# A change to a kernel

A Trainium2 kernel in raw Bass. Each change is traced through the code before it is run; then its result is given, and at the end why.

## The inputs

From the reference program:

~~~python
kernel_name = 'mk_conv_seq_d4_conv_nhwc384_r4_611aa4'
~~~

The reference program's inputs, by name, type and shape:

~~~text
x: float32 [4, 32, 32, 96]
L0_conv_sin: float32 [32, 32, 8]
L0_conv_cos: float32 [32, 32, 8]
L0_conv_mask: float32 [12, 1024, 1024]
L0_conv_pos_w: float32 [3, 3, 1, 96]
L0_conv_pos_b: float32 [96]
L0_conv_ln1_g: float32 [96]
L0_conv_ln1_b: float32 [96]
L0_conv_q_w: float32 [96, 96]
L0_conv_q_b: float32 [96]
L0_conv_k_w: float32 [96, 96]
L0_conv_k_b: float32 [96]
L0_conv_v_w: float32 [96, 96]
L0_conv_v_b: float32 [96]
L0_conv_lepe_w: float32 [5, 5, 1, 96]
L0_conv_lepe_b: float32 [96]
L0_conv_out_w: float32 [96, 96]
L0_conv_out_b: float32 [96]
L0_conv_ln2_g: float32 [96]
L0_conv_ln2_b: float32 [96]
L0_conv_fc1_w: float32 [96, 384]
L0_conv_fc1_b: float32 [384]
L0_conv_fc2_w: float32 [384, 96]
L0_conv_fc2_b: float32 [96]
L0_conv_dw_w: float32 [3, 3, 1, 384]
L0_conv_dw_b: float32 [384]
L1_conv_ln_g: float32 [96]
L1_conv_ln_b: float32 [96]
L1_conv_w_in: float32 [384, 96]
L1_conv_w_out: float32 [96, 192]
L1_conv_f_wih_fw: float32 [288, 192]
L1_conv_f_whh_fw: float32 [288, 96]
L1_conv_f_bih_fw: float32 [288]
L1_conv_f_bhh_fw: float32 [288]
L1_conv_f_wih_rv: float32 [288, 192]
L1_conv_f_whh_rv: float32 [288, 96]
L1_conv_f_bih_rv: float32 [288]
L1_conv_f_bhh_rv: float32 [288]
L1_conv_b_wih_fw: float32 [288, 192]
L1_conv_b_whh_fw: float32 [288, 96]
L1_conv_b_bih_fw: float32 [288]
L1_conv_b_bhh_fw: float32 [288]
L1_conv_b_wih_rv: float32 [288, 192]
L1_conv_b_whh_rv: float32 [288, 96]
L1_conv_b_bih_rv: float32 [288]
L1_conv_b_bhh_rv: float32 [288]
L2_conv_n1_g: float32 [96]
L2_conv_n1_b: float32 [96]
L2_conv_w_in: float32 [96, 192]
L2_conv_b_in: float32 [192]
L2_conv_k_conv: float32 [3, 3, 1, 192]
L2_conv_on_g: float32 [192]
L2_conv_on_b: float32 [192]
L2_conv_w_out: float32 [192, 96]
L2_conv_b_out: float32 [96]
L2_conv_n2_g: float32 [96]
L2_conv_n2_b: float32 [96]
L2_conv_w1: float32 [96, 384]
L2_conv_b1: float32 [384]
L2_conv_w2: float32 [384, 96]
L2_conv_b2: float32 [96]
L3_conv_n1_g: float32 [96]
L3_conv_n1_b: float32 [96]
L3_conv_w_in: float32 [96, 192]
L3_conv_b_in: float32 [192]
L3_conv_k_conv: float32 [3, 3, 1, 192]
L3_conv_on_g: float32 [192]
L3_conv_on_b: float32 [192]
L3_conv_w_out: float32 [192, 96]
L3_conv_b_out: float32 [96]
L3_conv_n2_g: float32 [96]
L3_conv_n2_b: float32 [96]
L3_conv_w1: float32 [96, 384]
L3_conv_b1: float32 [384]
L3_conv_w2: float32 [384, 96]
L3_conv_b2: float32 [96]
~~~

## The kernel

This version passes the check below. Parts that the changes do not touch are left out, as marked.

~~~python
import concourse.bass as bass
from concourse import mybir
from concourse.alu_op_type import AluOpType as ALU
from contextlib import ExitStack, contextmanager
F = mybir.dt.float32
BF = mybir.dt.bfloat16
H16 = mybir.dt.float16
ACT = mybir.ActivationFunctionType
AX = mybir.AxisListType
NB = 4
HH = 32
L = HH * HH
N = NB * L
C = 96
# ... lines 15 to 18 left out
BANK = 512
# ... lines 20 to 23 left out
def semaphore(nc, name):
# ... lines 25 to 32 left out
def load(nc, tag, pairs):
    recycle(nc)
    with semaphore(nc, f"{tag}_sp_loaded") as sp_loaded, semaphore(nc, f"{tag}_act_loaded") as act_loaded, \
# ... lines 36 to 62 left out
def layernorm(nc, tag, srcs, dsts, gains, biases, means, eps):
# ... lines 64 to 66 left out
    with ExitStack() as ctx:
# ... lines 68 to 70 left out
        inverse = ctx.enter_context(nc.sbuf_tensor(f"{tag}_inverse", [C, BANK], F))
        mean = [ctx.enter_context(nc.psum_tensor(f"{tag}_mean{i}", [C, L], F)) for i in range(2)]
        var = ctx.enter_context(nc.psum_tensor(f"{tag}_var", [tiles, BANK], F))
# ... lines 74 to 81 left out
        def _(pe):
            for b in range(NB + 1):
                if b < NB:
                    if b >= 2:
                        pe.wait_ge(centered, n * (b - 1))
                    for k in range(2):
                        for h in range(n):
                            mm = pe.matmul(mean[b % 2][:, k * BANK:(k + 1) * BANK], average,
                                           srcs[h][:, b * L + k * BANK:b * L + (k + 1) * BANK],
                                           start=(h == 0), stop=(h == n - 1))
                    mm.then_inc(mean_ok, 1)
                if b >= 1:
                    pe.wait_ge(squared, n * b)
                    for k in range(2):
                        j = (b - 1) * 2 + k
                        for h in range(n):
                            mm = pe.matmul(var[:, :], collect[:, j, :],
                                           squares[h][:, (b - 1) % 2, k * BANK:(k + 1) * BANK],
                                           start=(j == 0 and h == 0), stop=(j == tiles - 1 and h == n - 1))
                    mm.then_inc(squares_used, 1)
            pe.wait_ge(inv_ok, 1)
            for b in range(NB):
                pe.wait_ge(centered, n * NB) if b < 2 else pe.wait_ge(scaled, n * (b - 1))
                for k in range(2):
                    mm = pe.matmul(mean[b % 2][:, k * BANK:(k + 1) * BANK], spread[:, 2 * b + k, :], inverse[:, :],
                                   start=True, stop=True)
                mm.then_inc(spread_ok, 1)
# ... lines 109 to 138 left out
def project(nc, tag, sources, weight, tiles, rows, finish, engine):
    ring = 4
    with ExitStack() as ctx:
        product = [ctx.enter_context(nc.psum_tensor(f"{tag}_product{k}", [128, L], F)) for k in range(ring)]
# ... lines 143 to 147 left out
        def _(pe):
            for i, (b, m) in enumerate(work):
                if i >= ring:
                    pe.wait_ge(taken, i - ring + 1)
                for k in range(2):
                    for s, source in enumerate(sources):
                        mm = pe.matmul(product[i % ring][0:rows, k * BANK:(k + 1) * BANK], weight(s, m),
                                       source[:, b * L + k * BANK:b * L + (k + 1) * BANK],
                                       start=(s == 0), stop=(s == len(sources) - 1))
                mm.then_inc(ready, 1)
# ... lines 158 to 165 left out
def depthwise(nc, tag, jobs, size, on_tensor, batch=tuple(range(NB))):
# ... lines 167 to 171 left out
    with ExitStack() as ctx:
        sem = lambda name: ctx.enter_context(semaphore(nc, f"{tag}_{name}"))
        tap_done, ident_ok, diag_ok, summed, taken = map(sem, ("tap_done", "ident", "diag", "summed", "taken"))
        ident = ctx.enter_context(nc.sbuf_tensor(f"{tag}_ident", [P, P], F))
        diag = {k: ctx.enter_context(nc.sbuf_tensor(f"{tag}_diag{k}", [P, T_, P], F)) for k in diag_jobs}
        out_ps = [ctx.enter_context(nc.psum_tensor(f"{tag}_sum{i}", [P, BANK], F)) for i in range(8)]
# ... lines 178 to 187 left out
        def _(act):
            act.wait_ge(ident_ok, 2)
            for k in diag_jobs:
                for tap in range(T_):
                    act.activation(diag[k][:, tap, :], ident[:, :], ACT.Identity,
                                   scale=jobs[k][1][:, tap:tap + 1]).then_inc(diag_ok, 1)
# ... lines 194 to 200 left out
        def _(pe):
            for i, (k, b, half) in enumerate(shared):
# ... lines 203 to 210 left out
                for tap in range(T_):
                    dy, dx = tap // size, tap % size
                    mm = pe.matmul(out_ps[i % 8][:, :], diag[k][:, tap, :],
                                   padded[:, b, y0 + dy:y0 + dy + HALF, dx:dx + HH],
                                   start=(tap == 0 and addend is None), stop=(tap == T_ - 1))
                mm.then_inc(summed, 1)
# ... lines 217 to 249 left out
T = 16
NC = L // T
UNROLL = 4
GC = 2 * NB
# ... lines 254 to 278 left out
def gru_weights(nc, ctx, wih_d, whh_d):
# ... lines 280 to 286 left out
    with ExitStack() as c:
        negated = c.enter_context(nc.sbuf_tensor("g_negated", [C + 2, 1], F))
        tmp = lambda n, s, d=F: c.enter_context(nc.sbuf_tensor("g_" + n, s, d))
# ... lines 290 to 293 left out
        power, scale = tmp("power", [C + 2, 1], I32), tmp("scale", [C + 2, 1], I32)
        load(nc, "g", [(wih[0][:, :, :], wih_d[0:C]), (wih[1][:, :, :], wih_d[C:2 * C + 2]), (whh[:, :, :], whh_d)])
        clear(nc, "g", [wi[:, :, :, :, C:128], wp[:, :, :, C:128]])
        with ExitStack() as c2:
            in_row, everywhere = (c2.enter_context(nc.psum_tensor(f"g_{n}", s, F))
# ... lines 299 to 324 left out
            def _(ve):
# ... lines 326 to 335 left out
                ve.tensor_scalar(scale[:, :], power[:, :], -1.0, (254 + 14) * E23, ALU.mult,
# ... lines 337 to 341 left out
                by = scale[:, :].bitcast(F)
# ... lines 343 to 349 left out
                for k in range(2):
                    gates = of_gate(wih[k][:, :, :])
                    for g, factor in ((0, by), (1, negated[:, :]), (2, by)):
                        ve.tensor_scalar(gates[:, :, g, :], gates[:, :, g, :], factor[0:K[k]], None, ALU.mult)
                ve.wait_ge(high, 1)
                ve.tensor_tensor(wp[:, 1, :, 0:C], whole, wp[:, 0, :, 0:C], ALU.subtract)
        split_bf16(nc, "g_wi", [(wih[k][:, :, :], rests[k][:, :, :], [wi[0:K[k], k, p, :, 0:C] for p in range(3)])
                                for k in range(2)])
    return wi, wp, unscale
def gru_phase(nc, inner, Y, wi, wp, unscale):
    with ExitStack() as c:
        def sb(n, s, d=F): return c.enter_context(nc.sbuf_tensor("g_" + n, s, d))
        def sem(n): return c.enter_context(semaphore(nc, "g_" + n))
        hp = [sb(f"hp{u}", [97, GC, 2], H16) for u in range(2)]
        gates = [sb(f"gates{u}", [C, GC, 6]) for u in range(2)]
        tn = [sb(f"tn{u}", [C, GC, 3]) for u in range(2)]
        e1 = [sb(f"e1{u}", [C, GC, 2]) for u in range(2)]
        hs = [sb(f"hs{u}", [C, 2, GC, 2]) for u in range(2)]
        zr_bank = {(u, k): c.enter_context(nc.psum_tensor(f"g_zr{u}{k}", [128, 2, 2, NB, 2 * T], F))
                   for u in range(2) for k in range(2)}
        n_bank = {(u, k): c.enter_context(nc.psum_tensor(f"g_n{u}{k}", [128, 4, 2 * NB, T], F))
                  for u in range(2) for k in range(2)}
        init, seen = sem("init"), sem("seen")
        pair = lambda n: [sem(f"{n}{u}") for u in range(2)]
        h1_ok, h2_ok, zr_mm, n_and_gates, pre, n_and_zh, h_ok, y_ok = map(
            pair, ("h1", "h2", "zr_mm", "n_and_gates", "pre", "n_and_zh", "h", "y"))
        block = c.enter_context(nc.Block())
        flat = lambda t: t.rearrange("p c e -> p (c e)")
        n_terms = {uk: t[:, 0:3].rearrange("p a c t -> p (a c) t").rearrange("p (c e) t -> p c e t", e=3)
                   for uk, t in n_bank.items()}
        column = lambda u, t: t if u == 0 else T - 1 - t
        def projections(pe, chunk, k, items):
            for d, g, half, i in items:
                u, K, (px, pw) = d // 2, (96, 98)[half], PRODUCTS[i]
                at = T + chunk * T if u == 0 else L - chunk * T
                o = n_terms[u, k][:, (d % 2) * NB:(d % 2 + 1) * NB, 2, :] if g == 2 else \
                    zr_bank[u, k][:, 1 - g, d % 2, :, 0:T]
                x = inner[0:K, half, px, :, bass.ds(at, T)]
                first = d % 2 == 0 and half == 0 and g != 1 and i == 0
                pe.matmul(o, wi[0:K, half, pw, d * NG + g, :], x, start=first, stop=False, skip_group_check=True)
        items = [(d, g, half, i) for d in range(ND) for g in range(NG) for half in range(2)
                 for i in range(len(PRODUCTS))]
        @block.tensor
        def _(pe):
            pe.wait_ge(init, 4)
            projections(pe, 0, 0, items)
            with pe.Fori(0, NC // UNROLL) as i:
                for kk in range(UNROLL):
                    k = kk % 2
                    for t in range(T):
                        s = (i * UNROLL + kk) * T + t
                        for u in range(2):
                            at = column(u, t)
                            for e, ok, parts in ((1, h1_ok, 2), (0, h2_ok, 1)):
                                pe.wait_ge(ok[u], s + 1)
                                for g in range(2):
                                    for d in range(2):
                                        for part in range(parts):
                                            mm = pe.matmul(zr_bank[u, k][:, 1 - g, d, :, at],
                                                           wp[0:97, part, (2 * u + d) * NG + g, :],
                                                           hp[u][0:97, d * NB:(d + 1) * NB, e], start=False,
                                                           stop=(e == 0), skip_group_check=True)
                            mm.then_inc(zr_mm[u], 1)
                            for d in range(2):
                                for part in range(2):
                                    mm = pe.matmul(n_terms[u, k][:, d * NB:(d + 1) * NB, 0:2, at],
                                                   wp[0:97, part, (2 * u + d) * NG + 2, :],
                                                   hp[u][0:97, d * NB:(d + 1) * NB, :],
                                                   start=False, stop=(part == 1), skip_group_check=True)
                            mm.then_inc(n_and_gates[u], 1)
                            q = 2 * t + u
                            projections(pe, i * UNROLL + kk + 1, 1 - k,
                                        items[q * len(items) // (2 * T):(q + 1) * len(items) // (2 * T)])
        @block.vector
        def _(ve):
            for u in range(2):
                ve.memset(gates[u][:, :, :], 0.0).then_inc(init, 1)
                ve.wait_ge(init, 2 * u + 1)
                ve.memset(gates[u][:, :, 2:3], 1.0)
                ve.memset(hp[u][0:96, :, :], 0.0)
                ve.memset(hp[u][96:97, :, 1], 1.0)
                ve.memset(hp[u][96:97, :, 0], 0.0)
                ve.memset(hs[u][:, :, :, :], 0.0).then_inc(init, 1)
            ve.wait_ge(init, 4)
            for u in range(2):
                ve.sem_inc(h1_ok[u], 1)
                ve.sem_inc(h2_ok[u], 1)
                ve.sem_inc(y_ok[u], 1)
            def before_n(u, k, t, s):
                ve.wait_ge(n_and_gates[u], 2 * s + 2)
                ve.tensor_tensor_scan(flat(tn[u][:, :, :]), flat(gates[u][:, :, 0:6:2]),
                                      flat(n_terms[u, k][0:C, :, :, column(u, t)]),
                                      0.0, ALU.mult, ALU.add).then_inc(pre[u], 1)
            def z_times_h(u, t, s):
                ve.wait_ge(y_ok[u], s + 1)
                ve.scalar_tensor_tensor(e1[u][:, :, 1], gates[u][:, :, 3], -1.0, hs[u][:, 1 - t % 2, :, 1],
                                        ALU.add, ALU.mult).then_inc(n_and_zh[u], 1)
            def new_h(u, t, s):
                ve.wait_ge(n_and_zh[u], 2 * s + 2)
                keep = flat(gates[u][:, :, 0:6:3])
                ve.tensor_tensor_scan(flat(hp[u][0:C]), keep, flat(e1[u][:, :, :]), 0.0, ALU.mult,
                                      ALU.subtract).then_inc(h1_ok[u], 1)
                ve.tensor_tensor_scan(flat(hs[u][:, t % 2]), keep, flat(e1[u][:, :, :]), 0.0, ALU.mult,
                                      ALU.subtract).then_inc(h_ok[u], 1)
            def low_part(u, t, s):
                ve.wait_ge(h_ok[u], s + 1)
                ve.tensor_tensor(hp[u][0:C, :, 0], hs[u][:, t % 2, :, 1], hp[u][0:C, :, 1],
                                 ALU.subtract).then_inc(h2_ok[u], 1)
            with ve.Fori(0, NC // UNROLL) as i:
                for kk in range(UNROLL):
                    k = kk % 2
                    for t in range(T):
                        s = (i * UNROLL + kk) * T + t
# ... lines 463 to 467 left out
                        z_times_h(1, t, s)
                        new_h(1, t, s)
                        low_part(1, t, s)
        @block.scalar
        def _(act):
            to_gate, to_tanh = act.alloc_register("g_to_gate"), act.alloc_register("g_to_tanh")
            act.reg_load(to_gate, unscale[0:1, 0:1].bitcast(mybir.dt.int32))
            act.reg_load(to_tanh, unscale[0:1, 1:2].bitcast(mybir.dt.int32))
            act.preload_act_table(ACT.Sigmoid)
            with act.Fori(0, NC // UNROLL) as i:
                for kk in range(UNROLL):
                    k = kk % 2
                    for t in range(T):
                        s = (i * UNROLL + kk) * T + t
                        for u in range(2):
                            zr = zr_bank[u, k][0:C, :, :, :, column(u, t)].rearrange("p g d b -> p g (d b)")
                            act.wait_ge(zr_mm[u], s + 1)
                            act.activation(gates[u][:, :, 3:5].rearrange("p c g -> p g c"), zr, ACT.Sigmoid,
                                           scale=to_gate).then_inc(n_and_gates[u], 1)
                            act.wait_ge(pre[u], s + 1)
                            act.activation(e1[u][:, :, 0], tn[u][:, :, 2], ACT.Tanh,
                                           scale=to_tanh).then_inc(n_and_zh[u], 1)
        @block.gpsimd
        def _(po):
            yv = Y[:, :, :].rearrange("p d (b t) -> p d b t", b=NB)
            with po.Fori(0, NC // UNROLL) as i:
                for kk in range(UNROLL):
                    k = kk % 2
                    for t in range(T):
                        s = (i * UNROLL + kk) * T + t
                        for u in range(2):
                            po.wait_ge(h_ok[u], s + 1)
                            if u:
                                po.sem_inc(seen, 1)
                            h = hs[u][:, t % 2, :, 1].rearrange("p (d b) -> p d b", d=2)
                            token = s if u == 0 else L - 1 - s
                            po.tensor_copy(yv[:, 2 * u:2 * u + 2, :, bass.ds(token, 1)],
                                           h.unsqueeze(3)).then_inc(y_ok[u], 1)
KR = 96
GROUPS_PER_HEAD = 2 * NB
CHUNKS_PER_HEAD = 4 * GROUPS_PER_HEAD
LAG = 2
BESIDE = (0, 1, 2, 3)
OTHER_TAPS = [tap for tap in range(25) if tap != 12]
def attention(nc, mask, q_rows, k_rows, v_tokens, o_parts, vpad, lepe, lepe_w):
    with ExitStack() as ctx:
        sb = lambda name, shape, dt=F: ctx.enter_context(nc.sbuf_tensor("a_" + name, shape, dt))
        sem = lambda name: ctx.enter_context(semaphore(nc, "a_" + name))
        masks = [[sb(f"mask{i}{c}", [128, L]) for c in range(4)] for i in range(2)]
        qs = [sb(f"q{i}", [KR, BANK], BF) for i in range(2)]
        ks = [sb(f"k{i}", [KR, L], BF) for i in range(2)]
        vs = [sb(f"v{i}", [128, 8, 32]) for i in range(2)]
# ... lines 520 to 527 left out
        scores = [ctx.enter_context(nc.psum_tensor(f"a_scores{i}", [128, L], F)) for i in range(2)]
        turned = [ctx.enter_context(nc.psum_tensor(f"a_turned{i}", [128, 4, 128], F)) for i in range(3)]
        o_ps = ctx.enter_context(nc.psum_tensor("a_o", [128, BANK], F))
# ... lines 531 to 550 left out
        def _(sp):
            sp.wait_ge(cleared, 4)
            def body(h, first, last):
                for half in range(2):
                    for b in range(NB):
                        p = b % 2
                        g = h * GROUPS_PER_HEAD + half * NB + b
                        if not (first and half == 0 and b < 2):
# ... lines 559 to 563 left out
                        if not (first and half == 0 and b < 3):
# ... lines 565 to 583 left out
        def _(po):
# ... lines 585 to 608 left out
            def body(h, first, last):
                for half in range(2):
                    for b in range(NB):
                        g = h * GROUPS_PER_HEAD + half * NB + b
                        if not (first and half == 0 and b < 2):
# ... lines 614 to 616 left out
                        po.sem_inc(v_may, 1)
                        po.wait_ge(convolved, done(g))
                        po.tensor_copy(vs[b % 2][:, :, 0:8], head).then_inc(v_ok, 1)
                        if b == 1 and not (half == 0 and first) and not (last and half == 1):
# ... lines 621 to 637 left out
        def _(pe):
            pe.wait_ge(cleared, 8)
            pe.wait_ge(ident_ok, 2)
            def score(n, c, p, g, cc, guard):
# ... lines 642 to 645 left out
                for k in range(2):
                    mm = pe.matmul(scores[n_par(cc)][:, k * BANK:(k + 1) * BANK], qs[p][:, c * 128:(c + 1) * 128],
                                   ks[p][:, k * BANK:(k + 1) * BANK], start=True, stop=True)
                mm.then_inc(scored, 1)
            def n_par(m):
                return m % 2
            def values(g, p, part, guard):
# ... lines 653 to 658 left out
                for j in range(4):
                    kt = 4 * part + j
                    mm = pe.matmul(o_ps[32 * j:32 * j + 32, :], vs[p][:, kt, :], probs_t[p][:, kt, :],
                                   start=(part == 0), stop=(part == 1), tile_position=(0, 32 * j))
                if part == 1:
                    mm.then_inc(o_done, 1)
            def turn(n, m, fresh0, fresh1):
                pe.wait_ge(expd, n + 1)
                for half, fresh, banks in ((0, fresh0, 2), (1, fresh1, 1)):
                    if not fresh:
                        pe.wait_ge(copied[half], n - banks + 1)
                    for k in range(4):
                        kt = half * 4 + k
                        mm = pe.transpose(turned_bank(half, m)[:, k, :], probs[m % 2][:, kt * 128:(kt + 1) * 128],
                                          ident[:, :])
                    mm.then_inc(turned_ok[half], 1)
            def body(h, first, last):
                for m, gi, c in chunk_steps():
                    n = h * CHUNKS_PER_HEAD + m
                    g = h * GROUPS_PER_HEAD + gi
                    if first and m == 0:
                        score(0, 0, 0, 0, 0, False)
                    if not (last and m == CHUNKS_PER_HEAD - 1):
                        ga = gi + (c == 3)
                        score(n + 1, (c + 1) % 4, ga % 2, h * GROUPS_PER_HEAD + ga, m + 1, not (first and m < 1))
                    if not (first and m == 0):
                        turn(n - 1, (m - 1) % CHUNKS_PER_HEAD, first and m < 3, first and m < 2)
                    if c == 2 and not (first and gi == 0):
                        values(g - 1, (gi - 1) % 2, 0, not (first and gi < 2))
                    if c == 0 and not (first and gi < 2):
# ... lines 689 to 695 left out
        def copy_turned(eng, half, n, m, g, gi, first):
            eng.wait_ge(turned_ok[half], n + 1)
            if m % 4 == 0 and not (first and gi < 2):
# ... lines 699 to 706 left out
        def _(ve):
            def body(h, first, last):
                for m, gi, c in chunk_steps():
# ... lines 710 to 715 left out
                    if not (first and m < 4):
                        ve.wait_ge(expd, n - 3)
                    ve.sem_inc(max_may, 1)
                    ve.tensor_tensor_reduce(out=negated[m % 4][:, :], in0=scores[m % 2][:, :],
                                            in1=masks[half][c][:, :], scale=-1.0, scalar=3.0e38, op0=ALU.add,
                                            op1=ALU.min, accum_out=negmax[m % 4][:, :]).then_inc(maxed, 1)
                    if not (first and m < LAG):
                        copy_turned(ve, 0, n - LAG, (m - LAG) % CHUNKS_PER_HEAD,
                                    h * GROUPS_PER_HEAD + (m - LAG) // 4, ((m - LAG) // 4) % GROUPS_PER_HEAD, first)
# ... lines 725 to 729 left out
        def _(act):
# ... lines 731 to 735 left out
            def body(h, first, last):
                for m, gi, c in chunk_steps():
# ... lines 738 to 740 left out
                    if not (first and m < 2):
                        act.wait_ge(turned_ok[1], n - 1)
                    act.activation(probs[m % 2][:, :], negated[m % 4][:, :], ACT.Exp, bias=negmax[m % 4][:, :],
                                   scale=-1.0).then_inc(expd, 1)
# ... lines 745 to 754 left out
def bass_program(nc, d):
# ... lines 756 to 759 left out
    with ExitStack() as ctx:
# ... lines 761 to 763 left out
        average = {w: ctx.enter_context(nc.sbuf_tensor(f"average{w}", [C, C], F)) for w in (C, 2 * C)}
        collect = {w: ctx.enter_context(nc.sbuf_tensor(f"collect{w}", [C, 8, 8], F)) for w in (C, 2 * C)}
        spread = ctx.enter_context(nc.sbuf_tensor("spread", [C, 8, C], F))
        with semaphore(nc, "zeroed") as zeroed, nc.Block() as block:
# ... lines 768 to 799 left out
def packed_vectors(nc, ctx, d):
    out, pairs = {}, []
    for table, names, rows in (("channel_vectors", CHANNEL_VECTORS, C), ("hidden_vectors", HIDDEN_VECTORS, 128)):
        t = ctx.enter_context(nc.sbuf_tensor(table, [rows, sum(tiles for _, tiles in names)], F))
        at = 0
# ... lines 805 to 817 left out
def mlp(nc, tag, x, xn, w):
    recycle(nc)
    conv = "taps" in w
    with ExitStack() as ctx:
# ... lines 822 to 832 left out
        if conv:
            with semaphore(nc, f"{tag}_centre") as centre, nc.Block() as block:
                @block.vector
                def _(ve):
                    ve.tensor_scalar(w["taps"][:, :, 4], w["taps"][:, :, 4], 1.0, None, ALU.add).then_inc(centre, 1)
# ... lines 838 to 842 left out
def retention_block(nc, d, x, v, vector_pairs, mean96, eps6, q_rows, k_rows, o_parts):
    with ExitStack() as outer:
        lepe = outer.enter_context(nc.sbuf_tensor("r_lepe", [C, N], F))
        lepe_w = outer.enter_context(nc.sbuf_tensor("r_lepe_w", [C, 25], F))
# ... lines 847 to 851 left out
        with ExitStack() as ctx:
# ... lines 853 to 876 left out
            with semaphore(nc, "r_signed") as signed, nc.Block() as block:
# ... lines 878 to 941 left out
            with ExitStack() as c2:
                tokens = [c2.enter_context(nc.psum_tensor(f"r_tokens{i}", [128, 4, 128], F)) for i in range(2)]
                made, taken = c2.enter_context(semaphore(nc, "r_vt_made")), c2.enter_context(
                    semaphore(nc, "r_vt_taken"))
                block = c2.enter_context(nc.Block())
                @block.tensor
                def _(pe):
                    for i in range(N // BANK):
                        if i >= 2:
                            pe.wait_ge(taken, i - 1)
                        for k in range(4):
                            t = i * BANK + k * 128
                            mm = pe.matmul(tokens[i % 2][:, k, 0:C], xn[:, t:t + 128], vw[:, :], start=True,
                                           stop=True)
                        mm.then_inc(made, 1)
                @block.scalar
                def _(act):
# ... lines 959 to 962 left out
                    for b in BESIDE:
                        act.activation(lepe[:, cols(b)].rearrange("c (y x) -> c y x", y=HH),
                                       vpad[:, b, 2:2 + HH, 2:2 + HH], ACT.Identity, bias=v["L0_lepe_b"][:, :],
                                       scale=lepe_w[:, 12:13])
# ... lines 967 to 972 left out
        with ExitStack() as ctx:
# ... lines 974 to 979 left out
            inverse = [ctx.enter_context(nc.psum_tensor(f"o_inverse{i}", [C, L], F)) for i in range(2)]
# ... lines 981 to 1009 left out
            def _(pe):
                pe.wait_ge(head_ok, 3)
                pe.wait_ge(inv_ok, 1)
                for b in range(NB):
                    if b >= 2:
                        pe.wait_ge(normed, b - 1)
                    for half in range(2):
                        mm = pe.matmul(inverse[b % 2][:, half * BANK:(half + 1) * BANK], head[:, b, :],
                                       norm[:, 0, half, :], start=True, stop=True)
                    mm.then_inc(spread_ok, 1)
# ... lines 1020 to 1040 left out
        with ExitStack() as ctx:
            xn = ctx.enter_context(nc.sbuf_tensor("o_xn", [C, N], F))
# ... lines 1043 to 1049 left out
def gru_block(nc, d, x, v, mean96, eps5):
    with ExitStack() as outer:
        z = outer.enter_context(nc.sbuf_tensor("s_z", [C, 2, N], F))
        with ExitStack() as mid:
            y = mid.enter_context(nc.sbuf_tensor("s_y", [C, ND, N], F))
            with ExitStack() as ctx:
                wi, wp, unscale = gru_weights(nc, ctx, d["L1_wih"], d["L1_whh"])
                inner = ctx.enter_context(nc.sbuf_tensor("s_inner", [C + 2, 2, 3, NB, L + 2 * T], BF))
                with ExitStack() as c2:
# ... lines 1059 to 1061 left out
                    with semaphore(nc, "s_cleared") as cleared, nc.Block() as block:
# ... lines 1063 to 1081 left out
            with ExitStack() as ctx:
# ... lines 1083 to 1085 left out
                pair = ((0, 3), (2, 1))
# ... lines 1087 to 1102 left out
        w_out = outer.enter_context(nc.sbuf_tensor("s_w_out", [C, 2, C], F))
# ... lines 1104 to 1108 left out
TURNS = 8
# ... lines 1110 to 1117 left out
    w.update(raw=raw, w_in=sb("w_in_g", [C, 2 * C]), w_out=sb("w_out_g", [C, 2, C + 1]), w1=sb("w1_g", [C, FFN]),
             w2=sb("w2", [128, FT, C + 1]), taps=sb("taps", [C, 2, TAPS]), in_bias=sb("in_bias", [C, 2]),
             plain=sb("plain", [C, 2]), bias=sb("bias", [C + 1, 2]), up_bias=sb("up_bias", [128, FT]))
# ... lines 1121 to 1126 left out
def ema_prepare(nc, ctx, layers):
    recycle(nc)
    sb = lambda name, shape, dt=F: ctx.enter_context(nc.sbuf_tensor("e_" + name, shape, dt))
    centre, uncentre, ident = sb("centre", [C, C + 1]), sb("uncentre", [C + 1, C]), sb("ident", [128, 128])
# ... lines 1131 to 1133 left out
    with ExitStack() as c:
        tmp = lambda name, shape, dt=F: c.enter_context(nc.sbuf_tensor("e_" + name, shape, dt))
# ... lines 1136 to 1138 left out
        folded = c.enter_context(nc.psum_tensor("e_folded", [128, 2, 6], F))
        centred = c.enter_context(nc.psum_tensor("e_centred", [C + 1, 2, 2], F))
# ... lines 1141 to 1145 left out
        def _(po):
            po.memset(ident[:, :], 0.0).then_inc(filled, 1)
            po.memset(decay[:, :], 0.6).then_inc(filled, 1)
            po.memset(centre[:, 0:C], -1.0 / C).then_inc(filled, 1)
# ... lines 1150 to 1170 left out
        def _(act):
# ... lines 1172 to 1177 left out
            act.activation(spread[:, :, :], chosen[:, :].unsqueeze(2).broadcast_to([128, TURNS, 128]), ACT.Copy)
        @block.tensor
        def _(pe):
            for i, w in enumerate(layers):
                raw, to = w["raw"], folded[:, i, :]
                for f in range(FT):
                    pe.matmul(to[:, 3 + f:4 + f], raw["w1"][:, f * 128:(f + 1) * 128], w["n2_b"],
                              start=(i == 0 and f == 0), stop=True, skip_group_check=True)
                for m in range(2):
                    pe.matmul(to[0:C, m:m + 1], raw["w_in"][:, m * C:(m + 1) * C], w["n1_b"], start=False, stop=True,
                              skip_group_check=True)
                for s in range(2):
                    mm = pe.matmul(to[0:C, 2:3], raw["w_out"][:, s, :], w["on_b"][:, s:s + 1], start=False,
                                   stop=(s == 1), skip_group_check=True)
            mm.then_inc(bias_ok, 1)
            pe.wait_ge(set_up, 2)
            pe.wait_ge(plain_ok, 4)
            for i, w in enumerate(layers):
                mm = pe.matmul(centred[:, i, :], centre[:, :], w["plain"][:, :], start=(i == 0), stop=True,
                               skip_group_check=True)
            mm.then_inc(centred_ok, 1)
# ... lines 1199 to 1243 left out
    return centre, uncentre, ident, along_rows, along_columns, collect, spread, eps
def ema_layers(nc, layers, x, out, matrices):
    recycle(nc)
    centre, uncentre, ident, along_rows, along_columns, collect, spread, eps = matrices
# ... lines 1248 to 1250 left out
    bank = lambda h: slice(h * BANK, (h + 1) * BANK)
    R = C + 1
    with ExitStack() as c:
        sb = lambda name, shape, dt=F: c.enter_context(nc.sbuf_tensor("e_" + name, shape, dt))
        sem = lambda name: c.enter_context(semaphore(nc, "e_" + name))
        res = sb("res", [R, N])
        f_squares, m_squares, e_squares = sb("f_squares", [C, L]), sb("m_squares", [C, L]), sb("e_squares", [C, 2, L])
# ... lines 1258 to 1265 left out
        mix = [c.enter_context(nc.psum_tensor(f"e_mix{i}", [128, L], F)) for i in range(2)]
        turn = [c.enter_context(nc.psum_tensor(f"e_turn{i}", [128, BANK], F)) for i in range(2)]
        ring = [c.enter_context(nc.psum_tensor(f"e_ring{i}", [128, BANK], F)) for i in range(2)]
        f_centred, f_var, f_spread, in_ready = map(sem, ("f_centred", "f_var", "f_spread", "in_ready"))
        m_var, m_spread, up_ready, down_ready = map(sem, ("m_var", "m_spread", "up_ready", "down_ready"))
        turned, mixed, e_var, e_spread, out_ready, whole = map(
            sem, ("turned", "mixed", "e_var", "e_spread", "out_ready", "whole"))
        f_squared, f_copied, f_rooted, padded, turn_taken = map(
            sem, ("f_squared", "f_copied", "f_rooted", "padded", "turn_taken"))
        e_squared, e_copied, e_rooted, m_squared, m_rooted, gelu_ok, unloaded = map(
            sem, ("e_squared", "e_copied", "e_rooted", "m_squared", "m_rooted", "gelu_ok", "unloaded"))
        f_inverted, f_normed, tapped, token_centred, e_inverted, e_normed, e_added, m_inverted, m_normed, m_added = map(
            sem, ("f_inverted", "f_normed", "tapped", "token_centred", "e_inverted", "e_normed", "e_added",
                  "m_inverted", "m_normed", "m_added"))
        f_split, m_split, e_split, e_summed = map(sem, ("f_split", "m_split", "e_split", "e_summed"))
# ... lines 1281 to 1304 left out
        def _(pe):
            def variance(to, weight, t, done):
                for j in range(TURNS):
                    mm = pe.matmul(to[:, 0:128], weight[:, j, :, :].rearrange("p a b -> p (a b)"),
                                   t[:, j * 128:(j + 1) * 128], start=(j == 0), stop=(j == TURNS - 1))
                mm.then_inc(done, 1)
            def spread_half(to, h, parts, done):
                for j in range(4):
                    mm = pe.matmul(to[:, j * 128:(j + 1) * 128], spread[:, 4 * h + j, :], parts[:, :],
                                   start=(j == 0), stop=True, skip_group_check=True)
                mm.then_inc(done, 1)
            def turn_pairs(e, pairs):
                for p in pairs:
                    if p >= 2:
                        pe.wait_ge(turn_taken, TURNS * e + p - 1)
                    for s in range(2):
                        j = (2 * p + s) % TURNS
                        for m in range(2):
                            t = local[e % 2][:, m, :]
                            tile = t[:, j * 128:(j + 1) * 128] if p < TURNS // 2 else t[:, j:L:TURNS]
                            at = (2 * s + m) * C
                            mm = pe.transpose(turn[p % 2][:, at:at + C], tile, ident[0:C, 0:C])
                    mm.then_inc(turned, 1)
            def mix_tile(m):
                w = slice(m * C, (m + 1) * C)
                for j in range(TURNS):
                    pe.matmul(mix[m][0:C, j * 128:(j + 1) * 128], tokens[:, j, w], along_rows[:, :],
                              start=(j % 4 == 0), stop=False, skip_group_check=True)
                for j in range(TURNS):
                    for h in range(2):
                        mm = pe.matmul(mix[m][0:C, h * BANK + j:(h + 1) * BANK:TURNS], tokens[:, TURNS + j, w],
                                       along_columns[:, h * 64:(h + 1) * 64], start=False, stop=(j == TURNS - 1),
                                       skip_group_check=True)
                mm.then_inc(mixed, 1)
            def project_in(f, h):
                for m in range(2):
# ... lines 1341 to 1344 left out
                    pe.matmul(ring[m][0:C, :], weights(f)["w_in"][:, m * C:(m + 1) * C], f_xn[:, bank(h)],
                              start=True, stop=True).then_inc(in_ready, 1)
            def project_up(m, units):
                for u in units:
# ... lines 1349 to 1353 left out
                    pe.matmul(ring[u % 2][:, :], weights(m)["w1"][:, f * 128:(f + 1) * 128], m_xn[:, bank(h)],
                              start=True, stop=True).then_inc(up_ready, 1)
            for k in slots:
                f, v, e, m, g = stages(k)
                if f is not None and f < NB:
                    if k >= 3:
                        pe.wait_ge(e_copied, 2 * (k - 3) + 1)
                    for h in range(2):
                        pe.matmul(mix[0][0:R, bank(h)], centre[:, :], x[:, part(f, h)], start=True,
# ... lines 1363 to 1374 left out
                if m is not None:
                    for h in range(2):
                        pe.wait_ge(e_normed, 4 * m + 2 * (h + 1))
                        for s in range(2):
                            mm = pe.matmul(ring[h][0:R, :], weights(m)["w_out"][:, s, :], e_xn[:, s, bank(h)],
                                           start=(s == 0), stop=(s == 1))
                        mm.then_inc(out_ready, 1)
# ... lines 1382 to 1389 left out
                if f is not None:
# ... lines 1391 to 1397 left out
                    variance(ring[0], collect[C], f_squares, f_var)
                if e is not None:
                    turn_pairs(e, range(2, 4))
                if m is not None:
                    pe.wait_ge(m_squared, m + 1)
                    if g is not None:
                        pe.wait_ge(unloaded, 2 * (g - NB + 1))
                    variance(ring[1], collect[C], m_squares, m_var)
                if e is not None:
                    turn_pairs(e, range(4, 6))
                if f is not None:
                    pe.wait_ge(f_split, 4 * (f + 1))
                    for h in range(2):
                        if h and m is not None:
                            pe.wait_ge(m_rooted, m + 1)
                        spread_half(ring[h], h, f_parts, f_spread)
                    project_in(f, 0)
                if e is not None:
                    turn_pairs(e, range(6, 8))
                if f is not None:
                    project_in(f, 1)
                if m is not None:
                    pe.wait_ge(m_split, 4 * (m + 1))
                    for h in range(2):
                        if f is not None:
                            pe.wait_ge(padded, 4 * f + 3 + h)
                        spread_half(ring[h], h, m_parts, m_spread)
                if e is not None:
                    if f is not None and f < NB:
                        pe.wait_ge(f_copied, f + 1)
                    if e:
                        pe.wait_ge(e_copied, 2 * e)
# ... lines 1430 to 1440 left out
                if m is not None:
                    for h in range(2):
                        pe.wait_ge(gelu_ok, 2 * FT * m + 5 + h)
                        for t in range(FT):
                            mm = pe.matmul(ring[h][0:R, :], weights(m)["w2"][:, t, :], hidden[:, t, bank(h)],
                                           start=(t == 0), stop=(t == FT - 1))
                        mm.then_inc(down_ready, 1)
# ... lines 1448 to 1450 left out
        def _(act):
# ... lines 1452 to 1468 left out
            def gelu(m, units):
                for u in units:
                    h, f = u // FT, u % FT
                    act.wait_ge(up_ready, 2 * FT * m + u + 1)
                    act.activation(hidden[:, f, bank(h)], ring[u % 2][:, :], ACT.Gelu,
                                   bias=weights(m)["up_bias"][:, f:f + 1]).then_inc(gelu_ok, 1)
            def take_mix(e, m):
                act.wait_ge(mixed, 2 * e + m + 1)
                act.activation(e_squares[:, m, :], mix[m][0:C, :], ACT.Square).then_inc(e_squared, 1)
                act.activation(e_xn[:, m, :], mix[m][0:C, :], ACT.Copy).then_inc(e_copied, 1)
            act.wait_ge(edges, 8)
            for k in slots:
                f, v, e, m, g = stages(k)
                if f is not None:
                    if f < NB:
                        act.wait_ge(f_centred, 2 * (f + 1))
                        act.activation(f_squares[:, :], mix[0][0:C, :], ACT.Square).then_inc(f_squared, 1)
                        act.activation(res[:, own(f)], mix[0][0:R, :], ACT.Copy).then_inc(f_copied, 1)
                    else:
                        act.wait_ge(m_added, 2 * (f - NB + 1))
                        act.activation(f_squares[:, :], res[0:C, own(f)], ACT.Square).then_inc(f_squared, 1)
# ... lines 1490 to 1525 left out
        def _(ve):
            def taps(v, first, last):
                for tap in range(first, last):
# ... lines 1529 to 1548 left out
            def centre_tokens(e, way):
                ve.wait_ge(turn_taken, TURNS * e + 4 * (way + 1))
                blocks = slice(TURNS * way, TURNS * (way + 1))
                total = sums[:, blocks].unsqueeze(2).broadcast_to([128, TURNS, 2 * C])
                ve.scalar_tensor_tensor(tokens[:, blocks, :], total, -0.5 / C, tokens[:, blocks, :], ALU.mult,
                                        ALU.add).then_inc(token_centred, 1)
            def add_back(ready, i, column, added):
                for h in range(2):
                    ve.wait_ge(ready, 2 * i + h + 1)
                    ve.scalar_tensor_tensor(res[:, part(i, h)], ring[h][0:R, :], weights(i)["bias"][:, column:column + 1],
                                            res[:, part(i, h)], ALU.add, ALU.add).then_inc(added, 1)
            for k in slots:
                f, v, e, m, g = stages(k)
                if m is not None:
                    for h in range(2):
                        ve.wait_ge(e_spread, 2 * m + h + 1)
                        ve.wait_ge(e_copied, 2 * (m + 1))
                        for s in range(2):
                            ve.tensor_tensor(e_xn[:, s, bank(h)], e_xn[:, s, bank(h)], ring[h][0:C, :],
# ... lines 1568 to 1581 left out
                if f is not None:
# ... lines 1583 to 1586 left out
                    for h in range(2):
                        ve.wait_ge(f_spread, 2 * f + h + 1)
                        ve.tensor_tensor(f_xn[:, bank(h)], res[0:C, part(f, h)], ring[h][0:C, :],
# ... lines 1590 to 1596 left out
                if m is not None:
                    if m:
                        ve.wait_ge(up_ready, 2 * FT * m)
                    for h in range(2):
                        ve.wait_ge(m_spread, 2 * m + h + 1)
                        ve.tensor_tensor(m_xn[:, bank(h)], res[0:C, part(m, h)], ring[h][0:C, :],
# ... lines 1603 to 1609 left out
def kernel(**inputs):
# ... lines 1611 to 1614 left out
    a = {name: _np.asarray(value) for name, value in inputs.items()}
    pairs = _np.arange(C).reshape(-1, 2)[:, ::-1].reshape(-1)
    t = {"x": a["x"].reshape(N, C).T, "L0_mask": a["L0_conv_mask"]}
    for n in ("sin", "cos"):
        t["L0_" + n] = a["L0_conv_" + n].reshape(L, HD).T
    for n in ("pos_w", "lepe_w", "dw_w"):
        w = a["L0_conv_" + n]
        t["L0_" + n] = w.reshape(-1, w.shape[-1]).T
# ... lines 1623 to 1626 left out
    t["L1_w_in"], t["L1_w_out"] = a["L1_conv_w_in"].T, a["L1_conv_w_out"].T
    wih = _np.zeros((2 * C + 2, ND, NG * C), _np.float32)
    whh = _np.zeros((C + 1, ND, NG, C), _np.float32)
    for s, scan in enumerate(SCANS):
        ssm, way = scan.split("_")
        wih[:2 * C, s] = a[f"L1_conv_{ssm}_wih_{way}"].T
# ... lines 1633 to 1635 left out
        whh[:C, s] = a[f"L1_conv_{ssm}_whh_{way}"].T.reshape(C, NG, C)
        whh[C, s, 2] = bhh[2 * C:]
    t["L1_wih"], t["L1_whh"] = wih.reshape(2 * C + 2, ND * NG, C), whh.reshape(C + 1, ND * NG, C)
    for layer in ("L2", "L3"):
# ... lines 1640 to 1642 left out
        t[layer + "_k_conv"] = k.reshape(9, 2 * C).T
    vectors = {f"{name[:2]}_{name[8:]}": value for name, value in a.items() if value.ndim == 1}
# ... lines 1645 to 1659 left out
~~~

## The check

Each version is built for the chip and then run in the instruction-level simulator with its race detector on. The run must end, and the outputs must be finite and agree with the reference within bounds. A version can fail by a data race, a semaphore race, a deadlock, NaN or inf, wrong values, a read of memory that it has not written, or a refusal by the build. The simulator fills memory that was never written with NaN and refuses most reads of bytes that still belong to an earlier tile.

## Change 1, to the kernel above

~~~diff
--- before.py
+++ after.py
@@ -365,27 +365,28 @@
         tn = [sb(f"tn{u}", [C, GC, 3]) for u in range(2)]
         e1 = [sb(f"e1{u}", [C, GC, 2]) for u in range(2)]
         hs = [sb(f"hs{u}", [C, 2, GC, 2]) for u in range(2)]
-        zr_bank = {(u, k): c.enter_context(nc.psum_tensor(f"g_zr{u}{k}", [128, 2, 2, NB, 2 * T], F))
+        r_bank = {(u, k): c.enter_context(nc.psum_tensor(f"g_r{u}{k}", [128, 2, NB, 4 * T], F))
                    for u in range(2) for k in range(2)}
         n_bank = {(u, k): c.enter_context(nc.psum_tensor(f"g_n{u}{k}", [128, 4, 2 * NB, T], F))
                   for u in range(2) for k in range(2)}
         init, seen = sem("init"), sem("seen")
         pair = lambda n: [sem(f"{n}{u}") for u in range(2)]
-        h1_ok, h2_ok, zr_mm, n_and_gates, pre, n_and_zh, h_ok, y_ok = map(
-            pair, ("h1", "h2", "zr_mm", "n_and_gates", "pre", "n_and_zh", "h", "y"))
+        h1_ok, h2_ok, r_mm, n_and_r, pre, n_and_zh, h_ok, y_and_z = map(
+            pair, ("h1", "h2", "r_mm", "n_and_r", "pre", "n_and_zh", "h", "y_and_z"))
         block = c.enter_context(nc.Block())
         flat = lambda t: t.rearrange("p c e -> p (c e)")
         n_terms = {uk: t[:, 0:3].rearrange("p a c t -> p (a c) t").rearrange("p (c e) t -> p c e t", e=3)
                    for uk, t in n_bank.items()}
+        z_terms = {uk: t[:, 3].rearrange("p (d b) t -> p d b t", d=2) for uk, t in n_bank.items()}
         column = lambda u, t: t if u == 0 else T - 1 - t
         def projections(pe, chunk, k, items):
             for d, g, half, i in items:
                 u, K, (px, pw) = d // 2, (96, 98)[half], PRODUCTS[i]
                 at = T + chunk * T if u == 0 else L - chunk * T
                 o = n_terms[u, k][:, (d % 2) * NB:(d % 2 + 1) * NB, 2, :] if g == 2 else \
-                    zr_bank[u, k][:, 1 - g, d % 2, :, 0:T]
+                    z_terms[u, k][:, d % 2, :, :] if g == 1 else r_bank[u, k][:, d % 2, :, 0:T]
                 x = inner[0:K, half, px, :, bass.ds(at, T)]
-                first = d % 2 == 0 and half == 0 and g != 1 and i == 0
+                first = d % 2 == 0 and half == 0 and g != 2 and i == 0
                 pe.matmul(o, wi[0:K, half, pw, d * NG + g, :], x, start=first, stop=False, skip_group_check=True)
         items = [(d, g, half, i) for d in range(ND) for g in range(NG) for half in range(2)
                  for i in range(len(PRODUCTS))]
@@ -405,18 +406,20 @@
                                 for g in range(2):
                                     for d in range(2):
                                         for part in range(parts):
-                                            mm = pe.matmul(zr_bank[u, k][:, 1 - g, d, :, at],
+                                            to = (r_bank if g == 0 else z_terms)[u, k]
+                                            mm = pe.matmul(to[:, d, :, at],
                                                            wp[0:97, part, (2 * u + d) * NG + g, :],
                                                            hp[u][0:97, d * NB:(d + 1) * NB, e], start=False,
                                                            stop=(e == 0), skip_group_check=True)
-                            mm.then_inc(zr_mm[u], 1)
+                                    if e == 0 and g == 0:
+                                        mm.then_inc(r_mm[u], 1)
                             for d in range(2):
                                 for part in range(2):
                                     mm = pe.matmul(n_terms[u, k][:, d * NB:(d + 1) * NB, 0:2, at],
                                                    wp[0:97, part, (2 * u + d) * NG + 2, :],
                                                    hp[u][0:97, d * NB:(d + 1) * NB, :],
                                                    start=False, stop=(part == 1), skip_group_check=True)
-                            mm.then_inc(n_and_gates[u], 1)
+                            mm.then_inc(n_and_r[u], 1)
                             q = 2 * t + u
                             projections(pe, i * UNROLL + kk + 1, 1 - k,
                                         items[q * len(items) // (2 * T):(q + 1) * len(items) // (2 * T)])
@@ -434,14 +437,14 @@
             for u in range(2):
                 ve.sem_inc(h1_ok[u], 1)
                 ve.sem_inc(h2_ok[u], 1)
-                ve.sem_inc(y_ok[u], 1)
+                ve.sem_inc(y_and_z[u], 1)
             def before_n(u, k, t, s):
-                ve.wait_ge(n_and_gates[u], 2 * s + 2)
+                ve.wait_ge(n_and_r[u], 2 * s + 2)
                 ve.tensor_tensor_scan(flat(tn[u][:, :, :]), flat(gates[u][:, :, 0:6:2]),
                                       flat(n_terms[u, k][0:C, :, :, column(u, t)]),
                                       0.0, ALU.mult, ALU.add).then_inc(pre[u], 1)
             def z_times_h(u, t, s):
-                ve.wait_ge(y_ok[u], s + 1)
+                ve.wait_ge(y_and_z[u], 2 * s + 2)
                 ve.scalar_tensor_tensor(e1[u][:, :, 1], gates[u][:, :, 3], -1.0, hs[u][:, 1 - t % 2, :, 1],
                                         ALU.add, ALU.mult).then_inc(n_and_zh[u], 1)
             def new_h(u, t, s):
@@ -480,10 +483,12 @@
                     for t in range(T):
                         s = (i * UNROLL + kk) * T + t
                         for u in range(2):
-                            zr = zr_bank[u, k][0:C, :, :, :, column(u, t)].rearrange("p g d b -> p g (d b)")
-                            act.wait_ge(zr_mm[u], s + 1)
-                            act.activation(gates[u][:, :, 3:5].rearrange("p c g -> p g c"), zr, ACT.Sigmoid,
-                                           scale=to_gate).then_inc(n_and_gates[u], 1)
+                            r = r_bank[u, k][0:C, :, :, column(u, t)].rearrange("p d b -> p (d b)")
+                            act.wait_ge(r_mm[u], s + 1)
+                            act.activation(gates[u][:, :, 4], r, ACT.Sigmoid, scale=to_gate).then_inc(n_and_r[u], 1)
+                            act.wait_ge(n_and_r[u], 2 * s + 2)
+                            act.activation(gates[u][:, :, 3], n_bank[u, k][0:C, 3, :, column(u, t)], ACT.Sigmoid,
+                                           scale=to_gate).then_inc(y_and_z[u], 1)
                             act.wait_ge(pre[u], s + 1)
                             act.activation(e1[u][:, :, 0], tn[u][:, :, 2], ACT.Tanh,
                                            scale=to_tanh).then_inc(n_and_zh[u], 1)
@@ -502,7 +507,7 @@
                             h = hs[u][:, t % 2, :, 1].rearrange("p (d b) -> p d b", d=2)
                             token = s if u == 0 else L - 1 - s
                             po.tensor_copy(yv[:, 2 * u:2 * u + 2, :, bass.ds(token, 1)],
-                                           h.unsqueeze(3)).then_inc(y_ok[u], 1)
+                                           h.unsqueeze(3)).then_inc(y_and_z[u], 1)
 KR = 96
 GROUPS_PER_HEAD = 2 * NB
 CHUNKS_PER_HEAD = 4 * GROUPS_PER_HEAD
~~~

### Trace

1. The diff, hunk by hunk.
   - PSUM: `zr_bank` is replaced by `r_bank`, `[128, 2, NB, 4 * T]`. `n_bank` keeps its shape, and its row 3 becomes `z_terms`.
   - Semaphores: `zr_mm` becomes `r_mm`, `n_and_gates` becomes `n_and_r`, and `y_ok` becomes `y_and_z`.
   - `projections`: z goes to `z_terms`, r goes to `r_bank`, and `first` now excludes g = 2.
   - Tensor loop: z and r have new targets, and `r_mm` is raised after the r products with e = 0.
   - Vector: `before_n` waits `n_and_r`, and `z_times_h` waits `y_and_z` at 2s + 2.
   - Scalar: one Sigmoid becomes two, with a second wait between them.
   - GpSimd: its copy increments `y_and_z`.

2. Do the shapes fit? `r_bank` holds 2·4·64 = 512 fp32, which is 2048 bytes. `n_bank` holds 4·8·16 = 512 fp32, also 2048 bytes. Four of each make eight banks, as before. `n_terms` takes `t[:, 0:3]`, elements 0 to 383, and `z_terms` takes `t[:, 3]`, elements 384 to 511. The two views are disjoint and share one bank.

3. Does the new `first` erase a partial sum? `items` runs d, then g, then half, then product. For d = 0, g = 0 starts `r_bank[0,k]`. Next g = 1 starts `n_bank[0,k]` through its z area, and g = 2 follows with start False and finds clear bits. d = 1 starts nothing. d = 2 repeats this for u = 1. The Trainium skill's PSUM page says that `first_mm` clears the bits of the whole bank and that a later write overwrites where the bit is clear. No n value precedes the z start, so the sums survive. Recurrent products into n columns 0 and 1 overwrite with part 0 and add with part 1.

4. Is the other buffer free when projections clear it? At t = 0, u = 0 the tensor engine has passed `h1_ok` and `h2_ok` for the new chunk. Those follow the previous chunk's last u = 0 scan and both its Sigmoids. Items of u = 1 begin at q = 16, long after its last use of that buffer. The final chunk projects from the padded areas, at T + L for u = 0 and at 0 for u = 1, as before.

5. Does `r_mm` count correctly? It is raised inside the g loop when e = 0 and g = 0, after d = 1, so once per step. The e = 1 products precede it. For s = 0 the value is 1 and `act.wait_ge(r_mm[u], s + 1)` asks 1. At s = 17 it asks 18. z products follow, then the n products whose last one raises `n_and_r`. Matmuls complete in program order, so z is complete there too.

6. Can `n_and_r` be met by a wrong mix? Its incrementers are the r Sigmoid and the last n product. At s = 0 both give 2, and both waits ask 2. The n product of s + 1 needs `h1_ok` at s + 2, hence the scans of s, hence both increments of s. So 2s + 2 needs exactly both. The scalar engine waits after its own increment, so no cycle forms.

7. Can `y_and_z` be met by a wrong mix? Start is 1. Before step s, GpSimd has added up to s, and z adds s + 1, for a total of 2s + 2. At s = 0 that is 1 + 1 = 2. At s = 17 it is 1 + 17 + 18 = 36. At the last s, 63·16 + 15 = 1023 gives 2048. The copy for s needs `h_ok` of s, which needs this wait first, and the z of s + 1 does too. Every possible increment is required.

8. Are SBUF gates overwritten early? z writes gate column 3, r writes column 4. Scan columns 0, 2, 4 serve n, and 0, 3 serve h. The z of s + 1 follows the n product of s + 1, which follows `h2_ok`, raised by `low_part` after `h_ok`, so both keep reads are over. The r of s + 1 also follows `h2_ok`. `z_times_h` reads column 3 only after the z increment. Each view has shape [96, 8] in order d, b, matching GC. The new Sigmoid reads fp32 PSUM from the scalar engine, which is allowed.

9. Does the tensor engine write a bank being read? ACT reads `r_bank[u,k]` while z and n products go to `n_bank[u,k]`, a different bank. The z Sigmoid waits for the last n product. Writes of the next step wait for h, which needs z and tanh. Other writes target 1 − k or the other u. No write meets a read here.

10. Do two readers meet in `n_bank[u,k]`? The vector engine executes `ve.wait_ge(n_and_r[u], 2 * s + 2)` and then reads `n_terms[u, k][0:C, :, :, column(u, t)]`. The scalar engine executes `act.wait_ge(n_and_r[u], 2 * s + 2)` and then reads `n_bank[u, k][0:C, 3, :, column(u, t)]`. At s = 0, u = 0, value 2 releases both onto bank `g_n00`, partitions 0 to 95. The scan raises `pre`, which ACT awaits only after z. The z read raises `y_and_z`, awaited only by the later `z_times_h`. Neither is an edge between the two reads.

11. Do disjoint columns or read-only access excuse it? The Trainium skill's PSUM page says that ScalarE and VectorE accesses to one bank and quadrant collide even when both are reads and touch disjoint columns, and that wrong data can result. Before the change ACT read `zr_bank` and the vector engine read `n_bank`, so these releases did not meet. Lines 463 to 467, the order for u = 0, are left out, but u = 0 or 1 uses the same helpers. Vector order cannot remove the missing cross-engine edge, since one semaphore value frees both. At a middle step such as s = 17, value 36 does the same to k = 1, and at s = 1023 value 2048 does so again.

12. Weighing: start flags, counts, gate lifetimes and shapes all close. The remaining fault is the unordered ScalarE and VectorE access to one `n_bank`, present at every step and likely from the first. Since both accesses are reads of different bytes, some doubt remains whether the detector enforces the rule for read pairs. The forecast is a PSUM bank conflict at the first step of the recurrence.

Verdict before the run: it fails with a data race (chance of passing: 36 in 100).

### Result

The version failed with a data race.

~~~text
PsumBankConflict: PSUM bank conflict (core 0): Activation READ(g_n00) and the earlier DVE READ(g_n00) both use PSUM bank 4, partitions 0-31, and nothing orders them: the earlier instruction is DVE instruction #1407 and engine Activation is only synchronized with DVE instructions through #1406.
Prior Instruction I-10044 : DVE TensorScalarPtr wait:S[g_n_and_r0]>=R[DVE_tmp_10041] out=[dt.float32@g_tn0_set:[[24, 96], [1, 24]]] in=[dt.float32@g_gates0_set:[[48, 96], [2, 24]], 0, dt.float32@g_n00_set:[[512, 96], [16, 24]]] op0=AluOpType.mult reverse0=False op1=AluOpType.add reverse1=False apply_transpose=False is_tensor_scalar_addr=False is_scalar_tensor_tensor=True is_tensor_tensor_scan=True negate_second_output=False  update:S[g_pre0]++1
Current Instruction I-11612 : ACT Activation wait:S[g_n_and_r0]>=R[Activation_tmp_11609] out=[dt.float32@g_gates0_set+3:[[48, 96], [6, 8]]] in=[dt.float32@g_n00_set+384:[[512, 96], [16, 8]], 0, R[Activation_g_to_gate], 0] func=ActivationFunctionType.Sigmoid  update:S[g_y_and_z0]++1
~~~

## Trying a fix

Step 10 found it: DVE scan I-10044 (#1407) and z Sigmoid I-11612 both read `g_n00`, bank 4, released by `n_and_r`; Activation is synchronized only through #1406. Moving the `pre` wait before z supplies the missing edge and leaves the scan needing only r and n.

~~~diff
--- before.py
+++ after.py
@@ -487,8 +487,7 @@
                             act.wait_ge(r_mm[u], s + 1)
                             act.activation(gates[u][:, :, 4], r, ACT.Sigmoid, scale=to_gate).then_inc(n_and_r[u], 1)
-                            act.wait_ge(n_and_r[u], 2 * s + 2)
+                            act.wait_ge(pre[u], s + 1)
                             act.activation(gates[u][:, :, 3], n_bank[u, k][0:C, 3, :, column(u, t)], ACT.Sigmoid,
                                            scale=to_gate).then_inc(y_and_z[u], 1)
-                            act.wait_ge(pre[u], s + 1)
                             act.activation(e1[u][:, :, 0], tn[u][:, :, 2], ACT.Tanh,
                                            scale=to_tanh).then_inc(n_and_zh[u], 1)
~~~

`pre` at s + 1 means the scan has finished, and the scan itself waited for `n_and_r` at 2s + 2, so the z products are complete too. The next scan follows z through `y_and_z`, h and the products. The new risk is a deadlock if left-out lines 463 to 467 run `z_times_h` before `before_n`. That is unlikely, since the old gate read relied on the wait in `before_n`. Counts do not change, so passing is likely. Chance of passing: 90 in 100.

The patched version passed the check.

The run confirms that the `pre` wait orders the two reads and brings no deadlock or semaphore race; the patched version was not run on a chip. The forecast guessed at lines 463 to 467, and the pass bears out that their order does not deadlock. The patch cures the fault and keeps the split of r and z. It gives up the overlap of the z Sigmoid with the scan. No other printed place in this loop needs the same mending.

## Why change 1 failed

The deciding rule goes by PSUM bank and 32-partition quadrant: ScalarE and VectorE need an order between their accesses even where both only read and the columns are disjoint. The Trainium skill's PSUM page gives it, and the message reports a breach of it.

Before the change, separate banks protected these lines: in PSUM, ACT read only `zr_bank` in this loop, and DVE only `n_bank`. By that page a chip would be harmed if the reads overlap: `PSUM_COLLISION` and mostly wrong data for the readers. The single release value makes overlap likely (not run).

The trace in hindsight. The forecast before the run was right. Step 10 decided it, and step 11 supplied the rule. The result settles the doubt in step 12 whether the detector "enforces the rule for read pairs": it does. Step 11 is false where it says that vector order cannot remove the missing edge: had lines 463 to 467 run `z_times_h` before `before_n` for u = 0, its wait on `y_and_z` would have put the scan after the z Sigmoid. The finding for u = 0 thus rested on those left-out lines, and the message shows that they give no such order. Steps 6 and 7 hold: the counts of `n_and_r` and `y_and_z` stay the same in the patched version, which passed.

To carry over. When a change moves an operand into a PSUM bank that another engine already uses, check that semaphores order the two engines' accesses to that bank and quadrant, even if both only read and the columns are disjoint. One semaphore value that releases both engines is not an order between them.
